# A change to a kernel

A Trainium2 kernel in raw Bass. Each change is traced through the code before it is run; then its result is given, and at the end why.

## The inputs

From the reference program:

~~~python
kernel_name = 'mk_gps_d1_gnn_r32_3e2af1'
~~~

The reference program's inputs, by name, type and shape:

~~~text
x: float32 [3125, 256]
src: int32 [50000]
dst: int32 [50000]
edge_type_8: int32 [50000]
L0_gnn_basis: float32 [4, 256, 256]
L0_gnn_comp: float32 [8, 4]
L0_gnn_loop_w: float32 [256, 256]
L0_gnn_h_bias: float32 [256]
L0_gnn_ln_gamma: float32 [256]
L0_gnn_ln_beta: float32 [256]
L0_mix_W_qk: float32 [2, 256, 256]
L0_mix_b_qk: float32 [2, 256]
L0_mix_W_v: float32 [256, 256]
L0_mix_b_v: float32 [256]
L0_mix_gamma: float32 [256]
L0_mix_beta: float32 [256]
L0_ffn_router_w: float32 [32, 256]
L0_ffn_router_b: float32 [32]
L0_ffn_W1: float32 [32, 256, 64]
L0_ffn_b1: float32 [32, 64]
L0_ffn_W2: float32 [32, 64, 256]
L0_ffn_b2: float32 [32, 256]
~~~

## The kernel

This version passes the check below. Parts that the changes do not touch are left out, as marked.

~~~python
from contextlib import ExitStack
import concourse.bass as bass
from concourse import mybir
from concourse.bass import ds
P = 128
N, D, E = 3125, 256, 50000
R, B, X, H = 8, 4, 32, 64
KD = D // P
NT = -(-N // P)
LAST = N - (NT - 1) * P
NPAD = NT * P
WIN = 36
PAIR = 2
OCT = 8
NOCT = -(-E // (P * OCT))
ETAB = (NOCT + 1) * OCT
ROWG = 4
WROW = ROWG // PAIR
NWIN = ETAB // PAIR
TG = P // R
TC = ETAB // TG
CB = 512 // (TG * B)
PAIRS = (NT - 1) // 2
MAXO = PAIRS // 2
NZ = NOCT - (MAXO + 2 * PAIRS + 6)
LATE = NT - NZ
NPAIR = NT + X - 1
BIG = 3.0e38
GROUPS, GT = 5, NT // 5
GA = 3
EPS = 1e-5
FT = 4
ROW = 2 * D + 1
ROUND = float(3 << 22)
assert OCT == 4 * PAIR and ETAB % ROWG == 0 and NT % GROUPS == 0 and PAIRS % 2 == 0 and 2 * LATE <= NT
assert NPAIR % FT == 0 and NPAIR <= P
ALU = mybir.AluOpType
ACT = mybir.ActivationFunctionType
AX = mybir.AxisListType
F32, BF16 = mybir.dt.float32, mybir.dt.bfloat16
I32, U32 = mybir.dt.int32, mybir.dt.uint32
def rows(t):
    return P if t < NT - 1 else LAST
def pairs_within(g):
    return [w for w in range(PAIRS + 1) if min(2 * w + 1, NT - 1) // GT == g]
def within(n):
    return max(0, min(n, NT))
class Tally:
    def __init__(self, sem, at=0):
        self.sem, self.at = sem, at
    def mark(self, instruction, by=1):
        instruction.then_inc(self.sem, by)
        self.at += by
        return self.at
def gps_layer(nc, x, src_t, type_rows, dst_t, dst_rows, basis, comp, loop_w, h_bias, ln_gamma, ln_beta,
              w_qk, b_qk, w_v, b_v, bn_gamma, bn_beta, router_w, router_b, w1, b1_t, w2, b2, relation_of,
              group_mask, out):
    with ExitStack() as ctx:
        def sb(name, shape, dt=F32):
            return ctx.enter_context(nc.sbuf_tensor(name, shape, dt))
        def sem(name):
            return ctx.enter_context(nc.semaphore(name))
        xn_d = nc.dram_tensor("xn_d", [N, D], F32).ap()
        bounds_d = nc.dram_tensor("bounds_d", [2, NWIN], I32).ap()
        early_d = nc.dram_tensor("early_d", [NT, P, 2 * D], F32).ap()
        rows_d = nc.dram_tensor("rows_d", [N, 2 * D], F32).ap()
        acc_raw = sb("acc_raw", [P, KD * B * NPAD])
        acc = acc_raw[:, :].rearrange("p (c n) -> p c n", n=NPAD)
        both = sb("both", [P, NT * ROW])
        xn_raw = both[:, 0:NT * (D + 1)]
# ... lines 71 to 75 left out
        wmat = sb("wmat", [P, OCT, B, WIN])
        hit = sb("hit", [P, OCT // 2, WIN])
        rel = sb("rel", [P, ETAB])
        wts = sb("wts", [P, B, ETAB])
        src_i = sb("src_i", [P, ETAB], I32)
# ... lines 81 to 87 left out
        gath_flat = gath[:, :, :].rearrange("p a f -> p (a f)")
        base_bc = gath_flat[:, OCT * D - NWIN:OCT * D].bitcast(I32)
        type_g = acc_raw[:, 0:TC * P].bitcast(I32)
        type_hot = gath_flat[:, 0:TC * P // 2].bitcast(BF16)
        dstr_i = gath_flat[:, 3 * ETAB:3 * ETAB + ROWG * P].bitcast(I32)
        wk_et = sb("wk_et", [P, 2 * KD * D])
        wk = wk_et[:, 0:KD * D].rearrange("p (k f) -> p k f", k=KD)
        et = wk_et[:, KD * D:2 * KD * D].rearrange("p (j f) -> p j f", j=2)
        wq = sb("wq", [P, KD, D])
        wv = sb("wv", [P, KD, D])
        cmat = sb("cmat", [P, KD, 2 * D])
        xst = sb("xst", [P, 2, KD, P])
        xin = sb("xin", [P, 2, D])
        eout = sb("eout", [P, 2, 2 * D])
        ident = sb("ident", [P, P])
        identb = sb("identb", [P, P], BF16)
        before = sb("before", [P, P], BF16)
        onesb = sb("onesb", [P, P], BF16)
        ones_pp = sb("ones_pp", [NPAIR, P])
        ones_row = ones_pp[0:1, :]
        iota_i = wmat[:, 0, :, :].rearrange("p b w -> p (b w)")[:, 0:P].bitcast(I32)
        iota = sb("iota", [P, P])
        part_i = sb("part_i", [P, 1], I32)
        part_col = sb("part_col", [P, 1])
        eps_col = sb("eps_col", [P, 1])
        neg_half = sb("neg_half", [P, 1])
        stats = sb("stats", [P, GT, 6])
        mv = sb("mv", [P, NT, 2])
        rstd = sb("rstd", [P, NT])
        nmr = sb("nmr", [P, NT])
        low = sb("low", [ETAB // ROWG, WROW], I32)
        high = sb("high", [ETAB // ROWG, WROW], I32)
        span = sb("span", [ETAB // ROWG, WROW], I32)
        span_row = sb("span_row", [1, NWIN], I32)
        flag = sb("flag", [1, 2], I32)
        reach = sb("reach", [1, NZ * OCT // PAIR], I32)
        late = sb("late", [1, 2], I32)
        top = sb("top", [P, (PAIRS + 1) * KD])
        cols = sb("cols", [P, 8])
        qk_col = sb("qk_col", [P, 2, KD])
        bn_col = sb("bn_col", [P, 2, KD])
        hb_col = sb("hb_col", [P, 2, KD])
        parts = sb("parts", [P, 4, 3], BF16)
        rest = sb("rest", [P, 2, 4])
        shift3 = sb("shift3", [3, D], BF16)
        bias3 = sb("bias3", [3, 2 * D], BF16)
        bv_bc = sb("bv_bc", [P, D])
        gam_bc = sb("gam_bc", [P, D])
        rw = sb("rw", [X, D])
# ... lines 137 to 142 left out
        ps = [ctx.enter_context(nc.psum_tensor(f"ps{i}", [P, 512], F32)) for i in range(8)]
# ... lines 144 to 171 left out
        v_own = Tally(sem("v_own"))
        p_own = Tally(sem("p_own"))
        part_made = sem("part_made")
        rows_stored = sem("rows_stored")
        y_zeroed = sem("y_zeroed")
# ... lines 177 to 182 left out
        hit_built = sem("hit_built")
        wmat_built = sem("wmat_built")
# ... lines 185 to 262 left out
        EI = len(early_in)
# ... lines 264 to 267 left out
               wv[:, :, :].rearrange("p k f -> p (k f)").rearrange("p (b n) -> p b n", b=B)]
        y = wm_flat[:, 0:2 * D].rearrange("p (j f) -> p j f", j=2)
        yg = wm_flat[:, 2 * D:4 * D].rearrange("p (j f) -> p j f", j=2)
        x2nt = gath[:, 0:2, :].rearrange("p j (k n) -> p j k n", k=KD)
        stat_a = gath[:, 2, 0:6]
        stat_b = gath[:, 2, 8:14]
        mv_ab = gath[:, 2, 16:24].rearrange("p (j l c) -> p j l c", j=2, l=2)
        rs_ab = gath[:, 2, 24:28].rearrange("p (j l) -> p j l", j=2)
        best = gath[:, 2, 48:56]
        best_i = gath[:, 2, 64:72].bitcast(U32)
        best_f = gath[:, 2, 80:81]
        wts_flat = wts[:, :, :].rearrange("p b t -> p (b t)")
        oh = gath_flat[:, 1600:1600 + NT * X // 2].bitcast(BF16).rearrange("p (t e) -> p t e", e=X)
        oh_sum = wts_flat[:, 800:800 + (NT + 1) * X // 2].bitcast(BF16).rearrange("p (t e) -> p t e", e=X)
        rk = wts_flat[:, 0:NT * X].rearrange("p (t e) -> p t e", e=X)
        rank_pick = gath_flat[:, 3 * D:3 * D + NT * X].rearrange("p (t e) -> p t e", e=X)
        cnt = rel[:, 0:X]
        seg_end = rel[:, X:2 * X]
        seg_base = rel[:, 2 * X:3 * X]
        full = rel[:, 3 * X:4 * X]
        split = rel[:, 4 * X:5 * X]
        pair_end = rel[:, 5 * X:6 * X]
        pos_f = rel[:, 6 * X:6 * X + NT]
        hi_f = rel[:, 7 * X:7 * X + NT]
        lo_f = rel[:, 8 * X:8 * X + NT]
        passed = wts_flat[:, 0:4 * X].rearrange("p (c e) -> p c e", e=X)
        facts = cols[:, 0:4]
        spread = wts_flat[:, 4 * X:4 * X + 4 * NPAIR].rearrange("p (c j) -> p c j", j=NPAIR)
        limit = wts_flat[:, 4 * X + 4 * NPAIR:4 * X + 5 * NPAIR]
        above = wts_flat[:, 4 * X + 5 * NPAIR:4 * X + 6 * NPAIR]
        inv_f = wts_flat[:, 4 * X + 6 * NPAIR:4 * X + 6 * NPAIR + NT]
        inv_i = sb("inv_i", [P, NT], I32)
        pair_i = sb("pair_i", [1, 2, NPAIR], I32)
        at = 0
        w1_sb = acc_raw[:, at:at + X * KD * H].rearrange("p (e k h) -> p e k h", k=KD, h=H)
        at += X * KD * H
        w2_sb = acc_raw[0:H + 1, at:at + X * D]
        at += X * D
        b1_sb = acc_raw[0:H, at:at + X]
        at += X
        xts = acc_raw[:, at:at + NT * D]
        lo_hot = acc_raw[:, at:at + NT * P // 2].bitcast(BF16).rearrange("p (t n) -> p t n", n=P)
        hi_eq = acc_raw[:, at + NT * P // 2:at + NT * P // 2 + NT * NT].rearrange("p (t n) -> p t n", n=NT)
        hi_at = at + NT * P // 2 + NT * NT
        hi_tab = acc_raw[:, hi_at:hi_at + NT * NT].bitcast(BF16).rearrange("p (t c n) -> p t c n", c=2, n=NT)
        at += NT * D
        f_ys = acc_raw[:, at:at + NT * D]
        assert at + NT * D <= KD * B * NPAD
        w1_flat = w1_sb.rearrange("p e k h -> p (e k h)")
        f_w = gath_flat[:, 0:2 * FT * KD * H].rearrange("p (j s h) -> p j s h", j=2, s=FT)
        f_hts = gath_flat[0:H + 1, 2 * FT * KD * H:2 * FT * (KD * H + P)].rearrange("p (j s n) -> p j s n", j=2, n=P)
        NG = NPAIR // FT
        block = ctx.enter_context(nc.Block())
        def edge_schedule(octet):
            for i in range(MAXO):
                octet(i, "max", i)
            q = MAXO
            octet(q, "max_last", None)
            octet(q + 1, "sum_first", None)
            q += 2
            for i in range(PAIRS - 1):
                octet(i + q, "sum", i)
            q += PAIRS - 1
            octet(q, "sum_last", PAIRS - 1)
            octet(q + 1, "small_a", None)
            octet(q + 2, "small_b", None)
            octet(q + 3, "small_c", None)
# ... lines 335 to 343 left out
        def row_values(eng, row, greatest):
            return nc.values_load_multi_w_load_instructions(row, engines=(eng.engine,), min_val=0, max_val=greatest)[1]
        @block.sync
        def _(sp):
# ... lines 348 to 359 left out
            sp.wait_ge(bounds_stored, 32)
            sp.dma_start(base_bc, bounds_d[0:1, :].to_broadcast([P, NWIN])).then_inc(bounds_loaded, 16)
            sp.dma_start(base_row[:, :], bounds_d[0:1, :]).then_inc(bounds_loaded, 16)
            sp.dma_start(span_row[:, :], bounds_d[1:2, :]).then_inc(bounds_loaded, 16)
# ... lines 364 to 371 left out
            for dst, frm in ((wk[:, :, :], w_qk[1].rearrange("(k p) f -> p k f", p=P)),
# ... lines 373 to 376 left out
                             (rb_row[:, :], router_b.rearrange("(a e) -> a e", a=1)),
                             (bv_bc[:, :], b_v.rearrange("(a f) -> a f", a=1).to_broadcast([P, D])),
                             (gam_bc[:, :], ln_gamma.rearrange("(a f) -> a f", a=1).to_broadcast([P, D]))):
                sp.dma_start(dst, frm).then_inc(weights_loaded, 16)
            with nc.allow_non_contiguous_dma(reason="a few short bias vectors as columns"):
# ... lines 382 to 387 left out
            def load_basis(m):
                sp.dma_start(basis_sb[m], basis[:, m * P:(m + 1) * P, :].rearrange("b p f -> p b f")).then_inc(basis_loaded[m], 16)
# ... lines 390 to 420 left out
            def load_early(t):
                sp.dma_start(early_in[t % EI][0:rows(t), :], early_d[t, 0:rows(t), :]).then_inc(early_loaded[t % EI], 16)
            def store_rows(t):
                sp.wait_ge(lnb_done, t + 1)
                sp.dma_start(rows_d[t * P:t * P + rows(t), :], token[0:rows(t), t, 0:2 * D]).then_inc(rows_stored, 16)
# ... lines 426 to 440 left out
                    sp.dma_start(b1_sb, b1_t).then_inc(ffn_loaded, 16)
                store_rows(t)
            sp.wait_ge(f_stored, 16 * NT)
        @block.gpsimd
        def _(pool):
            g = nc.gpsimd
            p_own.mark(g.memset(ident[:, :], 0.0))
            p_own.mark(g.memset(identb[:, :], 0.0))
            p_own.mark(g.memset(before[:, :], 1.0))
            p_own.mark(g.memset(neg_half[:, :], -0.5))
            g.memset(onesb[:, :], 1.0).then_inc(consts_made, 1)
            g.memset(ones_pp[:, :], 1.0).then_inc(consts_made, 1)
            at = p_own.mark(g.iota(part_i[:, :], pattern=[[0, 1]], base=0, channel_multiplier=1))
            pool.wait_ge(p_own.sem, at)
            g.tensor_copy(part_col[:, :], part_i[:, :]).then_inc(part_made, 1)
            at = p_own.mark(g.iota(iota_i[:, :], pattern=[[1, P]], base=0, channel_multiplier=0))
            g.iota(reach[:, :], pattern=[[P, NZ], [0, OCT // PAIR]], base=P, channel_multiplier=0).then_inc(consts_made, 1)
            pool.wait_ge(p_own.sem, at)
            g.affine_select(out=ident[:, :], in_=ident[:, :], compare_op=ALU.not_equal, fill=1.0, base=0,
                            pattern=[[-1, P]], channel_multiplier=1).then_inc(consts_made, 1)
            g.affine_select(out=identb[:, :], in_=identb[:, :], compare_op=ALU.not_equal, fill=1.0, base=0,
                            pattern=[[-1, P]], channel_multiplier=1).then_inc(consts_made, 1)
            g.affine_select(out=before[:, :], in_=before[:, :], compare_op=ALU.is_gt, fill=0.0, base=0,
                            pattern=[[1, P]], channel_multiplier=-1).then_inc(consts_made, 1)
            g.tensor_copy(iota[:, :], iota_i[:, :]).then_inc(consts_made, 1)
            g.memset(acc_raw[:, TC * P:], 0.0).then_inc(acc_zeroed, 1)
            pool.wait_ge(xn_stored, 16 * (GROUPS + 1))
            pool.wait_ge(tables_loaded, 32)
            pool.wait_ge(rel_ready, 1)
            def octet(q, beside, i):
                for k in range(OCT):
                    pool.wait_ge(multiplied, OCT * q + k + 1)
                    g.indirect_dma_start(gath[:, k, :], None, xn_d,
                                         bass.IndirectOffsetOnAxis(ap=src_i[:, OCT * q + k:OCT * q + k + 1], axis=0)).then_inc(gathered[k], 16)
            edge_schedule(octet)
            pool.wait_ge(flag_ready, 2)
            far = pool.value_load(flag[0:1, 0:1], min_val=0, max_val=1)
            with pool.If(far > 0):
                pool.wait_ge(multiplied, OCT * (NOCT + 1))
                with pool.Fori(0, NOCT * OCT) as t:
                    pool.wait_ge(slow_step, (2 * NT + 2) * t + 1)
                    g.tensor_copy(idx_st[:, 0:1], src_i[:, ds(t, 1)]).then_inc(slow_idx, 1)
                    pool.wait_ge(slow_idx, t + 1)
                    pool.sem_inc(slots_taken, 1)
                    g.indirect_dma_start(gath[:, 0, :], None, xn_d,
                                         bass.IndirectOffsetOnAxis(ap=idx_st[:, 0:1], axis=0)).then_inc(slow_gath, 16)
                    pool.wait_ge(slow_gath, 16 * t + 16)
            for t in range(1, NT + 4):
                pool.wait_ge(var_ab, within(t) + within(t - 3))
                if t >= 3:
                    pool.wait_ge(lna_done, within(t - 2))
                if t >= 6:
                    pool.wait_ge(lnb_done, within(t - 5))
                at = p_own.mark(g.tensor_scalar(rs_ab[:, t % 2, :], mv_ab[:, t % 2, :, 1], EPS, None, ALU.add))
                pool.wait_ge(p_own.sem, at)
                g.tensor_tensor(rs_ab[:, t % 2, :], rs_ab[:, t % 2, :], neg_half[:, 0:1].to_broadcast([P, 2]), ALU.pow).then_inc(rs_ready, 1)
                a = t - 2
                if 0 <= a < NT:
                    n = rows(a)
                    pool.wait_ge(lna_done, a + 1)
                    at = p_own.mark(g.tensor_tensor(yg[0:n, a % 2, :], y[0:n, a % 2, :], gam_bc[0:n, :], ALU.mult))
                    pool.wait_ge(early_loaded[a % EI], 16 * (a // EI + 1))
                    pool.wait_ge(p_own.sem, at)
                    g.tensor_tensor(x2[0:n, a, :], yg[0:n, a % 2, :], early_in[a % EI][0:n, D:2 * D], ALU.add).then_inc(x2_done, 1)
            pool.wait_ge(rows_stored, 16 * NT)
            pool.wait_ge(inv_ready, 1)
            for t in range(NT):
                n = rows(t)
                g.indirect_dma_start(token[0:n, t, 0:2 * D], None, rows_d,
                                     bass.IndirectOffsetOnAxis(ap=inv_i[0:n, t:t + 1], axis=0)).then_inc(f_in[t], 16)
            for t in range(NT):
                n = rows(t)
                pool.wait_ge(f_rows, t + 1)
                g.indirect_dma_start(out, bass.IndirectOffsetOnAxis(ap=inv_i[0:n, t:t + 1], axis=0),
                                     f_ys[0:n, t * D:(t + 1) * D], None).then_inc(f_stored, 16)
        @block.scalar
        def _(act):
            s = nc.scalar
            act.dma_start(comp_diag[:, :, :], group_mask).then_inc(types_loaded, 16)
            act.dma_start(rel_of[:, :], relation_of).then_inc(types_loaded, 16)
            act.dma_start(comp_rep[:, :], comp.rearrange("(a r) b -> a r b", a=1).to_broadcast([TG, R, B])).then_inc(types_loaded, 16)
            act.dma_start(type_g, type_rows.rearrange("(g a c) e -> g a (c e)", g=TG, a=1).to_broadcast([TG, R, TC * P])).then_inc(types_loaded, 16)
            act.dma_start(dst_i[:, :], dst_t).then_inc(tables_loaded, 16)
            act.dma_start(src_i[:, :], src_t).then_inc(tables_loaded, 16)
            act.wait_ge(eps_made, 1)
            def xnt_out(w):
                n = 2 * P if w < PAIRS else P
                act.wait_ge(turned, w + 1)
                s.copy(xnt[:, :, 2 * P * w:2 * P * w + n],
                       ps_mix[w % 2][:, :].rearrange("p (k n) -> p k n", k=KD)[:, :, 0:n]).then_inc(xnt_ready, 1)
# ... lines 531 to 570 left out
                def first(j):
                    if beside in ("sum", "sum_last"):
                        act.wait_ge(summed, 2 * i + 1)
                        act.wait_ge(keyed, 2 * i + j + 2)
                        s.activation(et[:, j, :], ps_mix[j][:, 0:D], ACT.Exp).then_inc(exped, 1)
                    if beside == "early":
                        act.wait_ge(early_mult, 2 * i + j + 2)
                        act.wait_ge(eout_free, 2 * i + j + 1)
                        s.copy(eout[:, j, 0:D], ps_mix[j][:, 0:D]).then_inc(pre_out, 1)
# ... lines 580 to 638 left out
            def load_w1(g):
                experts = row_values(act, pair_i[0:1, 0, FT * g:FT * (g + 1)], X - 1)
                if g >= 2:
                    act.wait_ge(f_hid, g - 1)
                for f in range(FT):
                    s.copy(f_w[:, g % 2, f, :], w1_flat[:, ds(experts[f] * (KD * H), KD * H)]).then_inc(f_w1, 1)
                return experts
            def keep_turned(g):
                for j, t in enumerate(range(FT * g, min(FT * g + FT, NT), 2)):
                    n = min(2, NT - t)
                    act.wait_ge(f_turned, t + n)
                    s.copy(xts[:, t * D:(t + n) * D], ps[6 + j][:, 0:n * D]).then_inc(f_xt, n)
# ... lines 651 to 669 left out
            def turn(w):
                tiles = [2 * w, 2 * w + 1] if w < PAIRS else [NT - 1]
                pe.wait_ge(ln_done, tiles[-1] // GT + 1)
                pe.wait_ge(ln_act, (tiles[-1] // GT + 1) * GA)
                if w >= 2:
                    pe.wait_ge(xnt_ready, w - 1)
                for j, t in enumerate(tiles):
                    for k in range(KD):
                        ins = t_.transpose(ps_mix[w % 2][:, k * 2 * P + j * P:k * 2 * P + j * P + P],
                                           xn[:, t, k * P:(k + 1) * P], ident[:, :])
                ins.then_inc(turned, 1)
# ... lines 681 to 713 left out
            def key_max(m, first, n):
                for k in range(KD):
                    ins = t_.matmul(ps_mix[m][:, 0:n], wk[:, k, m * P:(m + 1) * P],
                                    xnt[:, k, ds(first, n)], start=k == 0, stop=k == KD - 1)
                ins.then_inc(max_mult, 1)
            def keys(j, n):
                for k in range(KD):
                    t_.matmul(ps_mix[j][0:n, 0:D], xst[:, j, k, 0:n], wk[:, k, :], start=k == 0, stop=False)
                t_.matmul(ps_mix[j][0:n, 0:D], onesb[0:3, 0:n], shift3[:, :], start=False, stop=True).then_inc(keyed, 1)
            def weigh(j, tile, n, start, stop):
                for m in range(KD):
                    ins = t_.matmul(ps_sum[m][:, 0:D + 1], et[0:n, j, m * P:(m + 1) * P], tile,
                                    start=start, stop=stop)
                ins.then_inc(summed, 1)
            def early(j, n):
                for k in range(KD):
                    t_.matmul(ps_mix[j][0:n, :], xst[:, j, k, 0:n], cmat[:, k, :], start=k == 0, stop=False)
                t_.matmul(ps_mix[j][0:n, :], onesb[0:3, 0:n], bias3[:, :], start=False, stop=True).then_inc(early_mult, 1)
            def turn_wq():
                pe.wait_ge(exped, NT)
                for m in range(KD):
                    for k in range(KD):
                        ins = t_.transpose(ps_mix[1][:, m * D + k * P:m * D + (k + 1) * P],
                                           wq[:, k, m * P:(m + 1) * P], ident[:, :])
                ins.then_inc(s_turned, 1)
            def turn_sums():
                pe.wait_ge(tn_ready, 2)
                for m in range(KD):
                    for k in range(KD):
                        ins = t_.transpose(ps_mix[0][:, k * D + m * P:k * D + (m + 1) * P],
                                           tn[:, m, k * P:(k + 1) * P], ident[:, :])
                ins.then_inc(s_turned, 1)
            def lam_product():
                pe.wait_ge(s_copied, 2)
                for m in range(KD):
                    for k in range(KD):
                        ins = t_.matmul(ps_sum[0][:, m * D:(m + 1) * D], tnt[:, k, m * P:(m + 1) * P], wv[:, k, :],
                                        start=k == 0, stop=k == KD - 1)
                ins.then_inc(lam_mult, 1)
            def m_product():
                pe.wait_ge(bn_ready, 2)
                for k in range(KD):
                    for m in range(KD):
                        t_.matmul(ps_mix[0][:, k * D:(k + 1) * D], wqt[:, m, k * P:(k + 1) * P], lam[:, m, :],
                                  start=m == 0, stop=m == KD - 1)
                for k in range(KD):
                    for m in range(KD):
                        ins = t_.matmul(ps_mix[1][:, k:k + 1], lam[:, m, k * P:(k + 1) * P], qk_col[:, 0, m:m + 1],
                                        start=m == 0, stop=m == KD - 1)
                ins.then_inc(m_mult, 1)
            def to_rows(n, bank, done):
                for c in range(n):
                    ins = t_.matmul(bank[0:3, c * P:(c + 1) * P], parts[:, c, :], identb[:, :], start=True, stop=True)
                ins.then_inc(done, 1)
# ... lines 768 to 819 left out
            def product(quarter, i):
                m = quarter // 2
                if quarter == 0:
                    pe.wait_ge(z_out, i + 1)
                if quarter % 2 == 0:
                    pe.wait_ge(basis_loaded[m], 16)
                    pe.wait_ge(z_staged, 2 * i + m + 1)
                for b in range(quarter % 2 * B // 2, (quarter % 2 + 1) * B // 2):
                    ins = t_.matmul(ps_mix[0][:, 0:D], zst[m][:, b, :], basis_sb[m][:, b, :],
                                    start=m == b == 0, stop=m == KD - 1 and b == B - 1)
                if quarter % 2 == 1:
                    ins.then_inc(z_part, 1)
            def octet(q, beside, i):
                for quarter in range(4):
                    edges(q, quarter)
                    piece(quarter, beside, i)
# ... lines 836 to 848 left out
            def product_half(j, m, t, n):
                for b in range(B):
                    ins = t_.matmul(ps[j % 2][0:n, 0:D], acc[:, m * B + b, t * P:t * P + n], basis_sb[m][:, b, :],
                                    start=m == b == 0, stop=m == KD - 1 and b == B - 1)
                return ins
# ... lines 854 to 908 left out
            def turn_tiles(g):
                for t in range(FT * g, min(FT * g + FT, NT)):
                    pe.wait_ge(f_in[t], 16)
                    if t >= FT:
                        pe.wait_ge(f_xt, t - t % 2 - FT + 2)
                    n = rows(t)
                    for k in range(KD):
                        at = t % 2 * D + k * P
                        ins = t_.transpose(ps[6 + t % FT // 2][:, at:at + n], token[0:n, t, k * P:(k + 1) * P], ident[0:n, 0:n])
                    ins.then_inc(f_turned, 1)
            def hidden(g, tiles):
                pe.wait_ge(f_xt, min(FT * g + FT, NT))
                if g >= 2:
                    pe.wait_ge(f_relu, FT * (g - 1))
                for f in range(FT):
                    pe.wait_ge(f_w1, FT * g + f + 1)
                    for k in range(KD):
                        ins = t_.matmul(ps[4 + g % 2][0:H, f * P:(f + 1) * P], f_w[:, g % 2, f, k * H:(k + 1) * H],
                                        xts[:, ds(tiles[f] * D + k * P, P)], start=k == 0, stop=k == KD - 1)
                ins.then_inc(f_hid, 1)
            def outer(g, experts):
                for f in range(FT):
                    pe.wait_ge(f_relu, FT * g + f + 1)
                    if g >= 2:
                        pe.wait_ge(f_y, FT * (g - 2) + f // 2 * 2 + 2)
                    t_.matmul(ps[g % 2 * 2 + f // 2][:, f % 2 * D:(f % 2 + 1) * D], f_hts[:, g % 2, f, :],
                              w2_sb[:, ds(experts[f] * D, D)], start=True, stop=True).then_inc(f_out, 1)
# ... lines 936 to 951 left out
        def _(v):
            d = nc.vector
            def own(at):
                v.wait_ge(v_own.sem, at)
# ... lines 956 to 966 left out
            def statistics(g):
                v.wait_ge(x_loaded[g], 16 if g < GROUPS - 1 else 32)
                for t in range(g * GT, (g + 1) * GT):
                    at = v_own.mark(d.bn_stats(stats[:, t % GT, :], xn[:, t, 0:D]))
                own(at)
                for t in range(g * GT, (g + 1) * GT):
                    at = v_own.mark(d.bn_aggr(mv[:, t, :], stats[:, t % GT, :]))
                own(at)
                v.sem_inc(var_ready, 1)
            def normalise(g):
                v.wait_ge(std_ready, g + 1)
                cut = slice(g * GT, (g + 1) * GT)
                at = v_own.mark(d.reciprocal(rstd[:, cut], rstd[:, cut]))
                own(at)
                d.scalar_tensor_tensor(nmr[:, cut], mv[:, cut, 0], -1.0, rstd[:, cut], ALU.mult, ALU.mult).then_inc(rstd_ready, 1)
                for t in range(g * GT + GA, (g + 1) * GT):
                    at = v_own.mark(d.tensor_scalar(xn[:, t, 0:D], xn[:, t, 0:D], mv[:, t, 0:1], rstd[:, t:t + 1], ALU.subtract, ALU.mult))
                own(at)
                v.sem_inc(ln_done, 1)
            for g in range(GROUPS + 1):
# ... lines 987 to 990 left out
                if g == 2:
                    v.wait_ge(types_loaded, 64)
                    d.tensor_scalar(type_hot, type_g, rel_of[:, :], None, ALU.is_equal).then_inc(hot_ready, 1)
                    d.tensor_tensor(comp_diag[:, :, :], comp_diag[:, :, :], comp_rep[:, :].unsqueeze(1).to_broadcast([P, TG, B]), ALU.mult).then_inc(hot_ready, 1)
                    v.wait_ge(hot_ready, 2)
                    rest_of = comp_diag[:, :, :].rearrange("p g b -> p (g b)")
# ... lines 997 to 1005 left out
            d.tensor_tensor(rel[:, :].rearrange("p (w j) -> p w j", j=PAIR), dst_i[:, :].rearrange("p (w j) -> p w j", j=PAIR),
                            base_bc.unsqueeze(2).to_broadcast([P, NWIN, PAIR]), ALU.subtract).then_inc(rel_ready, 1)
            v.wait_ge(consts_made, 7)
            v.wait_ge(rel_ready, 1)
            v.wait_ge(wts_ready, -(-TC // CB))
            def build_hit(q, half):
                w = OCT // 2
                n = 2 * q + half
                cut = ds(OCT * q + half * w, w) if not isinstance(q, int) else slice(OCT * q + half * w, OCT * q + half * w + w)
                v.wait_ge(wmat_built, n) if not isinstance(q, int) or n > 0 else None
                d.tensor_tensor(hit[:, :, :], rel[:, cut].unsqueeze(2).to_broadcast([P, w, WIN]),
                                iota[:, 0:WIN].unsqueeze(1).to_broadcast([P, w, WIN]), ALU.is_equal).then_inc(hit_built, 1)
            def build_weights(q, half):
                w = OCT // 2
                n = 2 * q + half
                cut = ds(OCT * q + half * w, w) if not isinstance(q, int) else slice(OCT * q + half * w, OCT * q + half * w + w)
                if not isinstance(q, int) or q > 0:
                    v.wait_ge(multiplied, OCT * q + half * w + w)
                v.wait_ge(hit_built, n + 1)
                d.tensor_tensor(wmat[:, half * w:half * w + w, :, :], hit[:, :, :].unsqueeze(2).to_broadcast([P, w, B, WIN]),
                                wts[:, :, cut].rearrange("p b t -> p t b").unsqueeze(3).to_broadcast([P, w, B, WIN]),
                                ALU.mult).then_inc(wmat_built, 1)
            for half in range(2):
                build_hit(0, half)
                build_weights(0, half)
            d.memset(acc_raw[:, 0:TC * P].bitcast(BF16), 0.0).then_inc(acc_zeroed, 1)
            for k in range(KD):
                blockk = cmat[:, k, k * P:(k + 1) * P]
# ... lines 1034 to 1042 left out
            def add_edges(q, half, bases):
                for w in range(half * OCT // PAIR // 2, (half + 1) * OCT // PAIR // 2):
                    v.wait_ge(multiplied, OCT * q + PAIR * (w + 1) + OCT)
                    for m in range(KD):
                        place = acc[:, m * B:(m + 1) * B, ds(bases[w], WIN)]
                        v.wait_ge(added, KD * (OCT // PAIR * q + w + 3) + m + 1)
                        d.tensor_tensor(place, place, ps_edge[w][:, m * B * WIN:(m + 1) * B * WIN].rearrange("p (b w) -> p b w", w=WIN),
                                        ALU.add).then_inc(added, 1)
                    if w % 2 == 0:
                        build_hit(q + 1, half)
                build_weights(q + 1, half)
            def reduce_max(i, m, n):
                v.wait_ge(max_mult, 2 * i + m + 1)
                d.tensor_reduce(top[:, ds(2 * i + m, 1)], ps_mix[m][:, 0:n], AX.X, ALU.max).then_inc(max_done, 1)
            def early_out(i, j):
                v.wait_ge(early_mult, 2 * i + j + 2)
                v.wait_ge(pre_out, 2 * i + j + 3)
                v.wait_ge(xin_loaded[j], 16 * i + 16)
                v.wait_ge(eout_free, 2 * i + j + 1)
                d.tensor_tensor(eout[:, j, D:2 * D], ps_mix[j][:, D:2 * D], xin[:, j, :], ALU.add).then_inc(mix_out, 1)
            def split3(ncol, at):
                own(at)
                at = v_own.mark(d.tensor_copy(parts[:, 0:ncol, 0], cols[:, 0:ncol]))
                own(at)
                at = v_own.mark(d.tensor_tensor(rest[:, 0, 0:ncol], cols[:, 0:ncol], parts[:, 0:ncol, 0], ALU.subtract))
                own(at)
                at = v_own.mark(d.tensor_copy(parts[:, 0:ncol, 1], rest[:, 0, 0:ncol]))
                own(at)
                at = v_own.mark(d.tensor_tensor(rest[:, 1, 0:ncol], rest[:, 0, 0:ncol], parts[:, 0:ncol, 1], ALU.subtract))
                own(at)
                return d.tensor_copy(parts[:, 0:ncol, 2], rest[:, 1, 0:ncol])
            def octet(q, beside, i):
# ... lines 1075 to 1093 left out
                elif beside == "early_last":
# ... lines 1095 to 1097 left out
                    v.wait_ge(xin_loaded[0], 16 * (PAIRS + 1))
                    d.tensor_tensor(eout[0:LAST, 0, D:2 * D], ps_mix[0][0:LAST, D:2 * D], xin[0:LAST, 0, :], ALU.add).then_inc(mix_out, 1)
                elif beside == "small_a":
                    v.wait_ge(summed, NT)
# ... lines 1102 to 1104 left out
                    for m in range(KD):
                        d.tensor_scalar(tn[:, m, :], ps_sum[m][:, 0:D], cols[:, m:m + 1], None, ALU.mult).then_inc(tn_ready, 1)
                elif beside == "small_b":
                    v.wait_ge(lam_mult, 1)
# ... lines 1109 to 1126 left out
                    for m in range(KD):
                        d.tensor_scalar(lam[:, m, :], lam[:, m, :], bn_col[:, 1, m:m + 1], None, ALU.add).then_inc(bn_ready, 1)
                elif beside == "small_c":
                    v.wait_ge(m_mult, 1)
                    v_own.mark(d.tensor_copy(cols[:, 0:KD], hb_col[:, 0, :]))
                    at = v_own.mark(d.tensor_tensor(cols[:, KD:2 * KD], ps_mix[1][:, 0:KD], hb_col[:, 1, :], ALU.add))
                    split3(4, at).then_inc(cols_ready, 1)
                add_edges(q, 1, bases)
# ... lines 1135 to 1146 left out
            own(at)
            d.tensor_scalar(flag[:, 0:1], high[0:1, 0:1], float(WIN - 1), None, ALU.is_gt).then_inc(flag_ready, 1)
            at = v_own.mark(d.tensor_tensor(reach[:, :], base_row[0:1, (NOCT - NZ) * OCT // PAIR:NOCT * OCT // PAIR], reach[:, :], ALU.subtract))
            own(at)
# ... lines 1151 to 1163 left out
            with v.If(far > 0):
                v.wait_ge(multiplied, OCT * (NOCT + 1))
                v.sem_inc(slow_step, 1)
                with v.Fori(0, NOCT * OCT) as t:
                    a = (2 * NT + 2) * t
                    v.wait_ge(slow_step, a + 1)
                    for b in range(B):
                        ins = d.scalar_tensor_tensor(far_w[:, b:b + 1], rel[:, ds(t, 1)], float(WIN), wts[:, b, ds(t, 1)], ALU.is_ge, ALU.mult)
                    d.tensor_copy(far_dst, dst_i[:, ds(t, 1)]).then_inc(slow_step, 1)
                    with v.Fori(0, NT) as w:
                        v.wait_ge(slow_step, a + 2 * w + 2)
                        d.tensor_scalar(sgath, iota[:, :], far_dst, None, ALU.is_equal).then_inc(slow_step, 1)
                        v.wait_ge(slow_step, a + 2 * w + 3)
                        d.tensor_tensor(far_w4.rearrange("p (b n) -> p b n", b=B),
                                        sgath.unsqueeze(1).to_broadcast([P, B, P]),
                                        far_w.unsqueeze(2).to_broadcast([P, B, P]), ALU.mult).then_inc(slow_built, 1)
                        d.tensor_scalar(far_dst, far_dst, float(-P), None, ALU.add)
                        v.wait_ge(slow_mult, NT * t + w + 1)
                        for m in range(KD):
                            place = acc[:, m * B:(m + 1) * B, ds(P * w, P)]
                            ins = d.tensor_tensor(place, place, ps_edge[m][:, :].rearrange("p (b n) -> p b n", b=B), ALU.add)
                        ins.then_inc(slow_step, 1)
                    v.wait_ge(slow_step, a + 2 * NT + 2)
# ... lines 1187 to 1194 left out
            for t in range(NT + 8):
                a, a2, b, b2, c = t - 1, t - 2, t - 4, t - 5, t - 8
                j = t % 2
                if t < NT:
# ... lines 1199 to 1201 left out
                    if t >= 2:
                        v.wait_ge(gelu_done, t - 1)
                    d.tensor_tensor(u[0:n, t % 2, :], x2n[0:n, t, :], early_in[t % EI][0:n, 0:D], ALU.add).then_inc(u_done, 1)
                if 0 <= c < NT:
                    m = rows(c)
# ... lines 1207 to 1230 left out
                if 0 <= c < NT:
                    own(at_c)
                    at_c = v_own.mark(d.tensor_scalar(oh[0:m, c, :], iota[0:m, 0:X], best_f[0:m, :], None, ALU.is_equal))
                if t >= 2 and (a2 < NT or b2 < NT):
                    v.wait_ge(rs_ready, t - 1)
                if 0 <= a2 < NT:
# ... lines 1237 to 1239 left out
                    d.tensor_scalar(y[0:n, a2 % 2, :], h[0:n, a2 % 2, :], mv_ab[0:n, 1 - j, 0, 0:1], rs_ab[0:n, 1 - j, 0:1],
                                    ALU.subtract, ALU.mult).then_inc(lna_done, 1)
                if 0 <= b2 < NT:
                    n = rows(b2)
                    d.tensor_scalar(x2n[0:n, b2, :], x2[0:n, b2, :], mv_ab[0:n, 1 - j, 1, 0:1], rs_ab[0:n, 1 - j, 1:2],
                                    ALU.subtract, ALU.mult).then_inc(lnb_done, 1)
                if 0 <= c < NT:
                    own(at_c)
                    d.tensor_tensor(oh_sum[:, c + 1, :], oh_sum[:, c, :], oh[:, c, :], ALU.add).then_inc(routed, 1)
            v.wait_ge(routed, NT)
            v.wait_ge(z_mult, LATE)
            v.wait_ge(counted, 1)
            at = v_own.mark(d.tensor_copy(cnt, ps[0][:, 0:X]))
            own(at)
            at = v_own.mark(d.tensor_tensor_scan(seg_end, onesb[:, 0:X], cnt, 0.0, ALU.mult, ALU.add))
            own(at)
            at = v_own.mark(d.tensor_tensor(seg_base, seg_end, cnt, ALU.subtract))
            own(at)
            v.wait_ge(rank_out, NT)
            at = v_own.mark(d.tensor_tensor(rk, rk, seg_base.unsqueeze(1).to_broadcast([P, NT, X]), ALU.add))
            own(at)
            at = v_own.mark(d.tensor_tensor(rank_pick, rk, oh, ALU.mult))
            own(at)
            at = v_own.mark(d.tensor_reduce(pos_f, rank_pick, AX.X, ALU.add))
            def floor_of_tiles(out, numbers, at):
                own(at)
                at = v_own.mark(d.tensor_scalar(out, numbers, 1.0 / P, 0.5 / P - 0.5, ALU.mult, ALU.add))
                own(at)
                at = v_own.mark(d.tensor_scalar(out, out, ROUND, None, ALU.add))
                own(at)
                at = v_own.mark(d.tensor_scalar(out, out, -ROUND, None, ALU.add))
                own(at)
                return at
            floor_of_tiles(hi_f, pos_f, at)
            at = v_own.mark(d.scalar_tensor_tensor(lo_f, hi_f, float(-P), pos_f, ALU.mult, ALU.add))
            at_eq = v_own.mark(d.tensor_tensor(hi_eq, hi_f.unsqueeze(2).to_broadcast([P, NT, NT]),
                                               iota[:, 0:NT].unsqueeze(1).to_broadcast([P, NT, NT]), ALU.is_equal))
            own(at)
            v_own.mark(d.tensor_tensor(lo_hot, lo_f.unsqueeze(2).to_broadcast([P, NT, P]),
                                       iota[:, :].unsqueeze(1).to_broadcast([P, NT, P]), ALU.is_equal))
            v.wait_ge(part_made, 1)
            own(at_eq)
            v_own.mark(d.tensor_scalar(hi_tab[:, :, 0, :], hi_eq, part_col[:, :], None, ALU.mult))
            at = v_own.mark(d.tensor_tensor(hi_tab[:, :, 1, :], hi_eq, iota[:, 0:NT].unsqueeze(2).to_broadcast([P, NT, NT]), ALU.mult))
            own(at)
            v.sem_inc(hot_built, 1)
            at = floor_of_tiles(full, seg_end, at)
            at = v_own.mark(d.scalar_tensor_tensor(split, full, float(P), seg_end, ALU.mult, ALU.is_lt))
            own(at)
            at = v_own.mark(d.tensor_tensor_scan(pair_end, onesb[:, 0:X], split, 0.0, ALU.mult, ALU.add))
            own(at)
            at = v_own.mark(d.tensor_tensor(pair_end, pair_end, full, ALU.add))
            v.wait_ge(inverted, 1)
            own(at)
            at = v_own.mark(d.tensor_scalar(inv_f, ps[1][:, NT:2 * NT], float(P), None, ALU.mult))
            own(at)
            d.tensor_tensor(inv_i[:, :], inv_f, ps[1][:, 0:NT], ALU.add).then_inc(inv_ready, 1)
            at = v_own.mark(d.tensor_scalar(passed[:, 0, :], pair_end, part_col[:, :], None, ALU.is_le))
            v_own.mark(d.scalar_tensor_tensor(passed[:, 1, :], pair_end, part_col[:, :], split, ALU.is_le, ALU.mult))
            v_own.mark(d.scalar_tensor_tensor(passed[:, 2, :], pair_end, part_col[:, :], cnt, ALU.is_le, ALU.mult))
            v_own.mark(d.scalar_tensor_tensor(passed[:, 3, 0:X - 1], pair_end[:, 0:X - 1], part_col[:, :], cnt[:, 1:X], ALU.is_le, ALU.mult))
            at = v_own.mark(d.tensor_copy(passed[:, 3, X - 1:X], cnt[:, 0:1]))
            own(at)
            at = v_own.mark(d.tensor_reduce(facts, passed, AX.X, ALU.add))
            own(at)
            at = v_own.mark(d.tensor_scalar(facts[:, 0:1], facts[:, 0:1], float(X - 1), None, ALU.min))
            at = v_own.mark(d.tensor_tensor(facts[:, 1:2], part_col[:, :], facts[:, 1:2], ALU.subtract))
            own(at)
            at = v_own.mark(d.tensor_scalar(facts[:, 1:2], facts[:, 1:2], float(NT - 1), None, ALU.min))
            own(at)
            v_own.mark(d.scalar_tensor_tensor(facts[:, 2:3], facts[:, 1:2], float(-P), facts[:, 2:3], ALU.mult, ALU.add))
            at = v_own.mark(d.scalar_tensor_tensor(facts[:, 3:4], facts[:, 1:2], float(-P), facts[:, 3:4], ALU.mult, ALU.add))
            own(at)
            d.tensor_tensor(spread[0:NPAIR, :, :], facts[0:NPAIR, :].unsqueeze(2).to_broadcast([NPAIR, 4, NPAIR]),
                            ident[0:NPAIR, 0:NPAIR].unsqueeze(1).to_broadcast([NPAIR, 4, NPAIR]), ALU.mult).then_inc(pairs_spread, 1)
            v.wait_ge(pairs_done, 1)
            known = ps[FT][:, 0:4 * NPAIR].rearrange("p (c j) -> p c j", j=NPAIR)
            v_own.mark(d.tensor_copy(pair_i[:, :, :], known[0:1, 0:2, :]))
            at = v_own.mark(d.tensor_scalar(limit, known[:, 2, :], part_col[:, :], BIG, ALU.is_le, ALU.mult))
            at = v_own.mark(d.tensor_scalar(above, known[:, 3, :], part_col[:, :], None, ALU.is_gt))
            own(at)
            at = v_own.mark(d.tensor_tensor(limit, limit, above, ALU.mult))
            at = v_own.mark(d.memset(f_hts[H:H + 1, :, :, :], 1.0))
            own(at)
# ... lines 1324 to 1326 left out
            def finish(t):
                n = rows(t)
                place = f_ys[0:n, t * D:(t + 1) * D]
                v.wait_ge(f_in[t], 16)
                d.tensor_tensor(place, place, token[0:n, t, D:2 * D], ALU.add).then_inc(f_rows, 1)
            for g in range(NPAIR // FT):
                tiles = row_values(v, pair_i[0:1, 1, FT * g:FT * (g + 1)], NT - 1)
# ... lines 1334 to 1342 left out
_INS = ["x", "src_t", "type_rows", "dst_t", "dst_rows", "L0_gnn_basis", "L0_gnn_comp", "L0_gnn_loop_w", "L0_gnn_h_bias",
# ... lines 1344 to 1361 left out
def kernel(**inputs):
# ... lines 1363 to 1368 left out
    for name in _INS:
        a = laid[name]
        arrays[f"in_{name}"] = a
        args.append(nc.dram_tensor(f"in_{name}", a.shape, mybir.dt.from_np(a.dtype), kind="ExternalInput").ap())
    args.append(nc.dram_tensor("out_0", (N, D), F32, kind="ExternalOutput").ap())
# ... lines 1374 to 1377 left out
~~~

## The check

Each version is built for the chip and then run in the instruction-level simulator with its race detector on. The run must end, and the outputs must be finite and agree with the reference within bounds. A version can fail by a data race, a semaphore race, a deadlock, NaN or inf, wrong values, a read of memory that it has not written, or a refusal by the build. The simulator fills memory that was never written with NaN and refuses most reads of bytes that still belong to an earlier tile.

## Change 1, to the kernel above

~~~diff
--- before.py
+++ after.py
@@ -109,6 +109,7 @@
         iota = sb("iota", [P, P])
         part_i = sb("part_i", [P, 1], I32)
         part_col = sb("part_col", [P, 1])
+        iota_b = sb("iota_b", [P, P], BF16)
         eps_col = sb("eps_col", [P, 1])
         neg_half = sb("neg_half", [P, 1])
         stats = sb("stats", [P, GT, 6])
@@ -289,7 +290,8 @@
         pair_end = rel[:, 5 * X:6 * X]
         pos_f = rel[:, 6 * X:6 * X + NT]
         hi_f = rel[:, 7 * X:7 * X + NT]
-        lo_f = rel[:, 8 * X:8 * X + NT]
+        hi_b = rel[:, 8 * X:8 * X + NT].bitcast(BF16)[:, 0:NT]
+        lo_b = rel[:, 9 * X:9 * X + NT].bitcast(BF16)[:, 0:NT]
         passed = wts_flat[:, 0:4 * X].rearrange("p (c e) -> p c e", e=X)
         facts = cols[:, 0:4]
         spread = wts_flat[:, 4 * X:4 * X + 4 * NPAIR].rearrange("p (c j) -> p c j", j=NPAIR)
@@ -307,7 +309,7 @@
         at += X
         xts = acc_raw[:, at:at + NT * D]
         lo_hot = acc_raw[:, at:at + NT * P // 2].bitcast(BF16).rearrange("p (t n) -> p t n", n=P)
-        hi_eq = acc_raw[:, at + NT * P // 2:at + NT * P // 2 + NT * NT].rearrange("p (t n) -> p t n", n=NT)
+        hi_eq = acc_raw[:, at + NT * P // 2:at + NT * P // 2 + NT * NT].bitcast(BF16)[:, 0:NT * NT].rearrange("p (t n) -> p t n", n=NT)
         hi_at = at + NT * P // 2 + NT * NT
         hi_tab = acc_raw[:, hi_at:hi_at + NT * NT].bitcast(BF16).rearrange("p (t c n) -> p t c n", c=2, n=NT)
         at += NT * D
@@ -462,6 +464,8 @@
                             pattern=[[-1, P]], channel_multiplier=1).then_inc(consts_made, 1)
             g.affine_select(out=before[:, :], in_=before[:, :], compare_op=ALU.is_gt, fill=0.0, base=0,
                             pattern=[[1, P]], channel_multiplier=-1).then_inc(consts_made, 1)
+            g.tensor_copy(iota_b[:, :], iota_i[:, :]).then_inc(part_made, 1)
+            pool.wait_ge(part_made, 2)
             g.tensor_copy(iota[:, :], iota_i[:, :]).then_inc(consts_made, 1)
             g.memset(acc_raw[:, TC * P:], 0.0).then_inc(acc_zeroed, 1)
             pool.wait_ge(xn_stored, 16 * (GROUPS + 1))
@@ -1270,17 +1274,18 @@
                 at = v_own.mark(d.tensor_scalar(out, out, -ROUND, None, ALU.add))
                 own(at)
                 return at
-            floor_of_tiles(hi_f, pos_f, at)
-            at = v_own.mark(d.scalar_tensor_tensor(lo_f, hi_f, float(-P), pos_f, ALU.mult, ALU.add))
-            at_eq = v_own.mark(d.tensor_tensor(hi_eq, hi_f.unsqueeze(2).to_broadcast([P, NT, NT]),
-                                               iota[:, 0:NT].unsqueeze(1).to_broadcast([P, NT, NT]), ALU.is_equal))
-            own(at)
-            v_own.mark(d.tensor_tensor(lo_hot, lo_f.unsqueeze(2).to_broadcast([P, NT, P]),
-                                       iota[:, :].unsqueeze(1).to_broadcast([P, NT, P]), ALU.is_equal))
-            v.wait_ge(part_made, 1)
+            at = floor_of_tiles(hi_f, pos_f, at)
+            v_own.mark(d.tensor_copy(hi_b, hi_f))
+            at = v_own.mark(d.scalar_tensor_tensor(lo_b, hi_f, float(-P), pos_f, ALU.mult, ALU.add))
+            v.wait_ge(part_made, 2)
+            own(at)
+            at_eq = v_own.mark(d.tensor_tensor(hi_eq, hi_b.unsqueeze(2).to_broadcast([P, NT, NT]),
+                                               iota_b[:, 0:NT].unsqueeze(1).to_broadcast([P, NT, NT]), ALU.is_equal))
+            v_own.mark(d.tensor_tensor(lo_hot, lo_b.unsqueeze(2).to_broadcast([P, NT, P]),
+                                       iota_b[:, :].unsqueeze(1).to_broadcast([P, NT, P]), ALU.is_equal))
             own(at_eq)
             v_own.mark(d.tensor_scalar(hi_tab[:, :, 0, :], hi_eq, part_col[:, :], None, ALU.mult))
-            at = v_own.mark(d.tensor_tensor(hi_tab[:, :, 1, :], hi_eq, iota[:, 0:NT].unsqueeze(2).to_broadcast([P, NT, NT]), ALU.mult))
+            at = v_own.mark(d.tensor_tensor(hi_tab[:, :, 1, :], hi_eq, iota_b[:, 0:NT].unsqueeze(2).to_broadcast([P, NT, NT]), ALU.mult))
             own(at)
             v.sem_inc(hot_built, 1)
             at = floor_of_tiles(full, seg_end, at)
~~~

### Trace

1. The diff, in order.
   - `iota_b`: a new SBUF tensor, [128,128] BF16, 256 bytes per partition.
   - `lo_f` goes. `hi_b` is placed at rel words 256..280 and `lo_b` at 288..312, each viewed as BF16 and cut to 25 elements.
   - `hi_eq` becomes the first 625 BF16 elements of its old 625-word area.
   - Pool: `iota_b` is copied from `iota_i` with an increment of `part_made`, followed by `pool.wait_ge(part_made, 2)` ahead of the `iota` copy.
   - Vector: `floor_of_tiles` now returns into `at`; a cast to `hi_b` is added; `lo_b`, `hi_eq`, `lo_hot` and both `hi_tab` halves use the BF16 tables; the wait on `part_made` goes from 1 to 2 and moves up.

2. Space. `iota_b` adds 256 bytes.
   - Large parts: `acc_raw` is 2·4·3200 words = 102400 bytes, `both` is 25·513 words = 51300.
   - `wmat` 4608, `hit` 576, `rel` 1600, `wts` 6400, `src_i` 1600, `wk_et` 4096, `wq`, `wv`, `xst` and `xin` 2048 each, `cmat` and `eout` 4096 each.
   - With the small tables, a `gath` of 2048 words (the size its views imply) and a `dst_i` of 1600 bytes, the sum is about 208000 of about 212,800 (about 208 KiB).
   - Declarations such as `base_row`, `comp_diag` and others among the left-out lines still come on top, so the total cannot be formed. A growth of 256 bytes is small against what remains, but a residue of doubt stays.

3. Is `iota_i` complete when the new copy reads it? Its iota carries `at = p_own.mark(...)`, and `pool.wait_ge(p_own.sem, at)` stands before the `affine_select` lines. The copy comes after those, so the data has landed on all cores.

4. `iota_i` lives in `wmat[:, 0]`, which Vector overwrites in `build_weights(0, 0)`. Could that write overtake the added reader? Vector first executes `v.wait_ge(consts_made, 7)`. The increments are `onesb`, `ones_pp`, `reach`, `ident`, `identb`, `before`, `iota`: exactly seven. The seventh is issued only after `pool.wait_ge(part_made, 2)`, which needs the `iota_b` copy complete. The overwrite is therefore ordered after both readers.

5. Does the new Pool wait block for ever, or can other increments meet it? Printed increments of `part_made` are the `part_col` copy and the `iota_b` copy, both earlier on the same queue and free of later dependencies. The value reaches 2 and no further. A wait for 2 needs both, in whichever order they complete, so it has one meaning. The printed Vector wait for 1 was raised to 2; no other wait on it is printed. Neither deadlock nor ambiguity appears.

6. Views of `rel`. NOCT = ceil(50000/1024) = 49 and ETAB = 50·8 = 400. `lo_b` ends at word 9·32+25 = 313, inside 400. `hi_f` holds 224..248, `hi_b` 256..280, `lo_b` 288..312; `pair_end` ends at 192. No overlap among these names. Each 25-word area viewed as BF16 has 50 elements, so the cut 0:25 is in bounds and starts on a word boundary. The old content of words 288..312 was edge data, read by Vector in `build_hit`; those reads precede many completion waits on the same queue, for instance the `wmat_built` chain and the routing loop. The overwrite is safe.

7. Dependencies on Vector. The Trainium skill warns that a same-engine read after write needs a semaphore, so each pair is traced.
   - `floor_of_tiles` ends in `own(at)`; `hi_f` is complete before the cast and before `lo_b` reads it. `pos_f` was waited for at that function's first `own(at)`.
   - The cast takes tally n+1 and the `lo_b` instruction n+2; `own(at)` waits for n+2, which requires both.
   - `hi_eq` at n+3 and `lo_hot` at n+4 then read `hi_b`, `lo_b` and `iota_b`; the last is covered by `v.wait_ge(part_made, 2)`.
   - `own(at_eq)` waits for n+3. Can the `lo_hot` increment substitute for that of `hi_eq`? The skill describes VectorE as strict FIFO, and n+3 is the earlier instruction, so the count n+3 means `hi_eq`.
   - `hi_tab` takes n+5 and n+6; `own(at)` at n+6 covers `lo_hot` too, before `v.sem_inc(hot_built, 1)`.
   The old early issue of `hi_eq` ahead of `own(at)` is gone, and no wait was lost with it.

8. Numbers. BF16 holds integers exactly up to 256. `hi_b` runs 0..24. `lo_b` is pos − 128·hi: for pos 0 this is 0, for 127 the rounding argument is 0.496, so hi = 0 and lo = 127; for 128 the argument is 0.504, hi = 1, lo = 0; for 3124 hi = 24, lo = 52. The multiply-add runs in fp32 internally and only the result is narrowed. `iota_b` holds 0..127, exact. The comparisons give the same 0 and 1.

   `hi_tab` was BF16 already; its products reach 127 and 24, exact. Padding partitions of tile 24 depend on left-out lines, but a finite position there within 0..3199 is represented exactly too.

9. Operand rules. `hi_eq` starts on a word address, its 1250-element view is cut to 625, and [25,25] fits. `hi_at` still skips the full 625 words, so `hi_tab` does not move. All operands start at partition 0, so no two inputs start in different quadrants. `part_col` stays fp32 as a pointer scalar, which the skill allows at its own dtype beside a BF16 stream. The narrow outputs go to SBUF, not PSUM. None of the changed instructions accumulates.

10. Other readers. `lo_f` has no remaining printed use. Consumers of `hot_built` read `lo_hot` and `hi_tab`, whose dtype and place are as before; the consuming matmuls are in left-out lines.

11. Weighing. No fault follows from the printed lines. The riskiest new access is the added Pool read of `iota_i` inside `wmat`; `pool.wait_ge(part_made, 2)` before the seventh `consts_made` increment closes it. The remaining doubt lies in SBUF space and unseen users of `part_made`. The forecast is a pass.

Verdict before the run: it passes the check (chance of passing: 89 in 100).

### Result

The version passed the check. It also gave the right result on a Trainium2 chip.

## Why change 1 passed

A near version failed with a data race:

~~~text
RaceCondition: Single-core race (core 0)
WRITE(wmat) without proper synchronization with prior op READ(wmat) which is Pool instruction #20, but this WRITE is only synchronized with Pool instructions through #19.
Prior Instruction I-303 :  PL TensorCopy out=[dt.bfloat16@iota_b_set:[[128, 128], [1, 128]]] in=[dt.int32@wmat_set:[[1152, 128], [1, 128]]]  update:S[part_made]++1
Current Instruction I-10187 : DVE TensorTensor wait:S[hit_built]>=1 out=[dt.float32@wmat_set:[[1152, 128], [1, 576]]] in=[dt.float32@hit_set:[[144, 128], [36, 4], [0, 4], [1, 36]], dt.float32@wts_set:[[1600, 128], [1, 4], [400, 4], [0, 36]]] op=AluOpType.mult  update:S[wmat_built]++1
~~~

From that version to this one:

~~~diff
--- before.py
+++ after.py
@@ -465,6 +465,7 @@
             g.affine_select(out=before[:, :], in_=before[:, :], compare_op=ALU.is_gt, fill=0.0, base=0,
                             pattern=[[1, P]], channel_multiplier=-1).then_inc(consts_made, 1)
+            g.tensor_copy(iota_b[:, :], iota_i[:, :]).then_inc(part_made, 1)
+            pool.wait_ge(part_made, 2)
             g.tensor_copy(iota[:, :], iota_i[:, :]).then_inc(consts_made, 1)
-            g.tensor_copy(iota_b[:, :], iota_i[:, :]).then_inc(part_made, 1)
             g.memset(acc_raw[:, TC * P:], 0.0).then_inc(acc_zeroed, 1)
             pool.wait_ge(xn_stored, 16 * (GROUPS + 1))
~~~

The easiest place to break is the added Pool reader of `iota_i`. That name is a view of `wmat[:, 0, :, :]`, and Vector's `build_weights(0, 0)` overwrites those bytes. Vector's only printed gate against Pool's constants before that write is `v.wait_ge(consts_made, 7)`.

The near version issued `g.tensor_copy(iota_b[:, :], iota_i[:, :])` after the `iota` copy and incremented only `part_made`. The seventh `consts_made` increment comes from the `iota` copy, so it said nothing about the later reader. The message names the pair: I-303 reads `wmat` as Pool #20, and I-10187 writes it while synchronised only through #19. The write covers 4·4·36 = 576 words, and `iota_i` is the first 128 of them.

This version moves the reader ahead and adds `pool.wait_ge(part_made, 2)`. The two printed increments are the `part_col` and `iota_b` copies, so the value 2 needs both. The `iota` copy, and with it the seventh increment, is issued only then.

The deciding rule comes from the message: a write must be ordered after the completion of every earlier reader. The explicit wait writes that order into the code; whether moving the reader ahead without the wait would also have passed is not shown. The chip gave the right result for this version; the near version on a chip is not run.

The trace in hindsight. The forecast was right. Step 4 decided it: it asked whether `build_weights(0, 0)` could overtake the new reader, counted seven `consts_made` increments, and closed the question with `pool.wait_ge(part_made, 2)`. That is the near version's race. The recount agrees: 102400 and 51300 bytes, tally n+1 to n+6, hi and lo of 0/127, 1/0 and 24/52. Step 2 could not form the total, step 5 could not see every user of `part_made`, and step 10 rested on left-out matmuls. The pass settles that space sufficed, that no hidden wait on `part_made` broke, and that the consumers work with the BF16 tables.

To carry over. When a change adds a reader of a scratch view that another engine later overwrites, check that the semaphore value the overwriter waits for cannot be reached before that new reader has completed, rather than only the readers already there.
